# A change to a kernel

A Trainium2 kernel in Tile for eight cores. Each change is traced through the code before it is run; then its result is given, and at the end why.

## The inputs

From the reference program:

~~~python
kernel_name = 'mk_decoder_preln_d1_seqx_r8_5b6403'
~~~

The reference program's inputs, by name, type and shape, before any split over the cores:

~~~text
x: bfloat16 [32, 128, 128]
ctx_1024: bfloat16 [32, 77, 128]
L0_attn_Wq: bfloat16 [128, 128]
L0_attn_bq: bfloat16 [128]
L0_attn_Wk: bfloat16 [128, 128]
L0_attn_bk: bfloat16 [128]
L0_attn_Wv: bfloat16 [128, 128]
L0_attn_bv: bfloat16 [128]
L0_attn_Wp: bfloat16 [128, 128]
L0_attn_bp: bfloat16 [128]
L0_xattn_Wq: bfloat16 [128, 128]
L0_xattn_bq: bfloat16 [128]
L0_xattn_Wk: bfloat16 [128, 128]
L0_xattn_bk: bfloat16 [128]
L0_xattn_Wv: bfloat16 [128, 128]
L0_xattn_bv: bfloat16 [128]
L0_xattn_Wo: bfloat16 [128, 128]
L0_xattn_bo: bfloat16 [128]
L0_ffn_Wg: bfloat16 [128, 8]
L0_ffn_bg: bfloat16 [8]
L0_ffn_W1: bfloat16 [8, 128, 512]
L0_ffn_b1: bfloat16 [8, 512]
L0_ffn_W2: bfloat16 [8, 512, 128]
L0_ffn_b2: bfloat16 [8, 128]
L0_ffn_gamma: bfloat16 [128]
L0_ffn_beta: bfloat16 [128]
~~~

## The kernel

This version passes the check below.

~~~python
import numpy as np
import ml_dtypes
from contextlib import ExitStack
from concourse import bass, mybir
from concourse.libnrt import (
    PhysicalAddress,
    get_dma_mask_from_physical,
    logical_to_physical_core_id,
)
BF = mybir.dt.bfloat16
F32 = mybir.dt.float32
ACT = mybir.ActivationFunctionType
OP = mybir.AluOpType
AX = mybir.AxisListType
ET = mybir.EngineType
SHARD = ("core_a", "core_b", "hbm")
PSUM = bass.MemoryType.PSUM
NK = 77
VW = 56
SC = float(1.0 / np.sqrt(8.0))
def input_shard_spec():
    return {"x": (SHARD, None, None), "ctx_1024": (SHARD, None, None)}
def _consts():
    d = np.arange(128)
    inv = 1.0 / 10000.0 ** (np.arange(0, 8, 2, dtype=np.float32) / 8)
    fr = np.arange(128, dtype=np.float32)[None, :] * inv[(d % 8) // 2][:, None]
    cos = np.cos(fr)
    sin = np.sin(fr) * np.where(d % 2 == 0, -1.0, 1.0)[:, None]
    f32 = np.concatenate([cos, sin], axis=1).astype(np.float32)
    mask = np.zeros((128, 4, 128), np.float32)
    for j in range(4):
        mask[(d % 32) // 8 == j, j, :] = 1.0
    bf = np.concatenate([np.eye(128, dtype=np.float32), mask.reshape(128, 512)], axis=1)
    return f32, bf.astype(ml_dtypes.bfloat16)
def kernel(tc, ins, outs):
    nc = tc.nc
    out = outs[0]
    f32c, bfc = _consts()
    d_f32 = nc.inline_tensor(f32c, name="c_f32")
    d_bf = nc.inline_tensor(bfc, name="c_bf")
    P = lambda s: "L0_" + s
    with ExitStack() as ctx:
        cpool = ctx.enter_context(tc.tile_pool(name="const", bufs=1))
        wk = ctx.enter_context(tc.tile_pool(name="work", bufs=2))
        hp = ctx.enter_context(tc.tile_pool(name="hid", bufs=3))
        ps_s = ctx.enter_context(tc.tile_pool(name="ps_s", bufs=2, space=PSUM))
        ps_m = ctx.enter_context(tc.tile_pool(name="ps_m", bufs=3, space=PSUM))
        ps_w = ctx.enter_context(tc.tile_pool(name="ps_w", bufs=1, space=PSUM))
        ctx.enter_context(tc.manual_schedule())
        def ct(name, shape, dt=BF):
            return cpool.tile(shape, dt, name=name)
        def mps(shape, dt=F32):
            return ps_m.tile(shape, dt, name="mp", tag="mp")
        sp = nc.sync
        xb = ct("xb", [128, 4, 128])
        cb = ct("cb", [128, 640])
        cf = ct("cf", [128, 256], F32)
        ident = cb[:, 0:128]
        mask4 = cb[:, 128:640].rearrange("p (j t) -> p j t", j=4)
        cosT, sinT = cf[:, 0:128], cf[:, 128:256]
        ones = ct("ones", [128, 256])
        nc.vector.memset(ones[:], 1.0)
        nhalf = ct("nhalf", [128, 2], F32)
        nc.vector.memset(nhalf[:], -0.5)
        eps = ct("eps", [128, 1], F32)
        nc.vector.memset(eps[:], 1e-5)
        rows = ct("rows", [128, 10, 128])
        BQ, BK, BQS, BKS, BV, BP, CQ, CK, CV, CO = range(10)
        nc.gpsimd.memset(rows[:], 0.0)
        xv = ins["x"][:, :, :].rearrange("b t d -> t b d")
        sp.dma_start(out=xb[:, 0:2, :], in_=xv[:, 0:2, :])
        sp.dma_start(out=xb[:, 2:4, :], in_=xv[:, 2:4, :])
        sp.dma_start(out=cb[:], in_=d_bf[:, :])
        def loadw(name, key, eng=sp):
            t = ct(name, [128, 128])
            eng.dma_start(out=t[:], in_=ins[P(key)][:, :])
            return t
        def loadrow(i, key, eng=sp):
            eng.dma_start(out=rows[0:1, i, :], in_=ins[P(key)][None, :])
        wq = loadw("wq", "attn_Wq")
        wkk = loadw("wk", "attn_Wk")
        loadrow(BQ, "attn_bq")
        loadrow(BK, "attn_bk")
        sp.dma_start(out=cf[:], in_=d_f32[:, :])
        wv = loadw("wv", "attn_Wv")
        loadrow(BV, "attn_bv")
        cx = ct("cx", [NK, 4, 128])
        sp.dma_start(out=cx[:], in_=ins["ctx_1024"][:, :, :].rearrange("b k d -> k b d"))
        w2r = ct("w2r", [128, 4, 128])
        WK2, WV2, WQ2, WO2 = range(4)
        def loadx(i, key):
            sp.dma_start(out=w2r[:, i, :], in_=ins[P("xattn_" + key)][:, :])
        loadx(WK2, "Wk")
        loadx(WV2, "Wv")
        loadx(WQ2, "Wq")
        loadx(WO2, "Wo")
        loadrow(CK, "xattn_bk")
        loadrow(CV, "xattn_bv")
        wp = loadw("wp", "attn_Wp")
        loadrow(BP, "attn_bp")
        loadrow(CQ, "xattn_bq")
        loadrow(CO, "xattn_bo")
        xp = ct("xp", [128, 2, 2, 128])
        for p in range(2):
            sp.dma_start(
                out=xp[:, p],
                in_=ins["x"][2 * p : 2 * p + 2, :, :].flatten().rearrange("(t i d) -> t i d", i=2, d=128),
            )
        w1 = ct("w1", [128, 8, 512])
        wl = ct("wl", [128, 8, 512])
        wg = ct("wg", [128, 8])
        wgl = ct("wgl", [128, 8])
        w2 = ct("w2", [128, 8, 4, 128])
        b2 = ct("b2", [128, 2, 128])
        gam = ct("gam", [128, 128])
        bet = ct("bet", [128, 128])
        nc.gpsimd.memset(b2[:], 0.0)
        W1 = ins[P("ffn_W1")]
        sp.dma_start(out=wg[0:127, :], in_=ins[P("ffn_Wg")][0:127, :])
        sp.dma_start(out=wg[127:128, :], in_=ins[P("ffn_bg")][None, :])
        sp.dma_start(out=wgl[:], in_=ins[P("ffn_Wg")][127:128, :].to_broadcast([128, 8]))
        sp.dma_start(out=w1[0:127, :, :], in_=W1[:, 0:127, :].rearrange("e d h -> d e h"))
        sp.dma_start(out=w1[127:128, :, :], in_=ins[P("ffn_b1")][:, :].unsqueeze(0))
        sp.dma_start(
            out=wl[:], in_=W1[:, 127:128, :].rearrange("e o h -> o e h").to_broadcast([128, 8, 512])
        )
        sp.dma_start(
            out=w2[:], in_=ins[P("ffn_W2")][:, :, :].rearrange("e (c p) d -> p e c d", p=128)
        )
        for b in range(2):
            sp.dma_start(out=b2[8 * b : 8 * b + 8, b, :], in_=ins[P("ffn_b2")][:, :])
        sp.dma_start(out=gam[:], in_=ins[P("ffn_gamma")][None, :].to_broadcast([128, 128]))
        sp.dma_start(out=bet[:], in_=ins[P("ffn_beta")][None, :].to_broadcast([128, 128]))
        onesp = ct("onesp", [128, VW])
        nc.gpsimd.memset(onesp[:], 0.0)
        nc.gpsimd.memset(onesp[:, 24:32], 1.0)
        va = ct("va", [128, 4, 16, VW])
        vx = ct("vx", [NK, 4, 16, VW])
        for p in range(2):
            nc.vector.memset(va[:, 2 * p : 2 * p + 2], 0.0)
        xhb = [ct(f"xhb{p}", [128, 2, 128]) for p in range(2)]
        cbb = [ct(f"cbb{p}", [128, 128]) for p in range(2)]
        every = [ct(f"every{p}", [128, 8, 2, 128]) for p in range(2)]
        wsw = ct("wsw", [128, 2, 128])
        def swap(copy, dst, src):
            o = dst.rearrange("p (c s) -> p c s", s=2)
            v = src.rearrange("p (c s) -> p c s", s=2)
            copy(out=o[:, :, 0], in_=v[:, :, 1])
            copy(out=o[:, :, 1], in_=v[:, :, 0])
        def ln_moments(srcs, mv=None):
            n = len(srcs)
            st = wk.tile([128, n, 6], F32, name="st", tag=f"st{n}")
            if mv is None:
                mv = wk.tile([128, n, 2], F32, name="mv", tag=f"mv{n}", bufs=4)
            for i, src in enumerate(srcs):
                nc.vector.bn_stats(out=st[:, i, :], in_=src)
            for i in range(n):
                nc.vector.bn_aggr(out=mv[:, i, :], in_=st[:, i, :])
            return mv
        def ln_stats(srcs, into=None):
            n = len(srcs)
            mv = ln_moments(srcs, into and into[0])
            ve = wk.tile([128, n], F32, name="ve", tag=f"ve{n}")
            nc.vector.tensor_scalar(
                out=ve[:].unsqueeze(2), in0=mv[:, :, 1:2], scalar1=1e-5, scalar2=None, op0=OP.add
            )
            rs = into[1] if into else wk.tile([128, n], F32, name="rs", tag=f"rs{n}", bufs=4)
            nc.gpsimd.tensor_tensor(out=rs[:], in0=ve[:], in1=nhalf[:, 0:n], op=OP.pow)
            return mv, rs
        def ln_apply(dst, src, mv, rs, i=0):
            nc.vector.tensor_scalar(
                out=dst,
                in0=src,
                scalar1=mv[:, i, 0:1],
                scalar2=rs[:, i : i + 1],
                op0=OP.subtract,
                op1=OP.mult,
            )
        def turn(shape, dt=F32):
            return ps_w.tile(shape, dt, name="wps", tag="wps")
        wps = turn([128, 512])
        def warm(n, rhs=None):
            rhs = cb[:, 0:512] if rhs is None else rhs
            w = rhs.shape[-1]
            for _ in range(n):
                nc.tensor.matmul(wps[:, 512 - w : 512], ones[:, 0:128], rhs, start=True, stop=True)
        flat = lambda t: t.rearrange("p b t -> p (b t)")
        pself = [[ct(f"ps{b}{h}", [128, 8, 128]) for h in range(2)] for b in range(4)]
        pcross = [[ct(f"pc{b}{h}", [NK, 8, 128]) for h in range(2)] for b in range(4)]
        xhT = [ct(f"xhT{p}", [128, 2, 128]) for p in range(2)]
        comb = [ct(f"comb{p}", [128, 2, 8], F32) for p in range(2)]
        acc = [ct(f"acc{p}", [128, 2, 128], F32) for p in range(2)]
        xbt = [ct(f"xbt{p}", [128, 2, 128], F32) for p in range(2)]
        xh = [ct(f"xh{p}", [128, 2, 128], F32) for p in range(2)]
        q2m = [ct(f"q2m{b}", [128, 4, 128]) for b in range(4)]
        xn = [ct(f"xn{p}", [128, 2, 128]) for p in range(2)]
        xt = [ct(f"xt{p}", [128, 2, 128]) for p in range(2)]
        n2 = [ct(f"n2{b}", [128, 128]) for b in range(4)]
        t2 = [ct(f"t2{b}", [128, 128]) for b in range(4)]
        qk = ct("qk", [128, 2, 512])
        qm = ct("qm", [128, 4, 4, 128])
        def ln1(p):
            src = [xb[:, 2 * p + b, :] for b in range(2)]
            mv = ln_moments(src)
            lv = wk.tile([128, 2], F32, name="lv", tag="lv")
            nc.scalar.activation(out=lv[:].unsqueeze(2), in_=mv[:, :, 1:2], func=ACT.Ln, bias=eps[:])
            rs = wk.tile([128, 2], F32, name="rs", tag="rs2", bufs=4)
            nc.scalar.activation(out=rs[:], in_=lv[:], func=ACT.Exp, scale=-0.5)
            sts1[p] = src, mv, rs
        def ln1_apply(p):
            src, mv, rs = sts1[p]
            for b in range(2):
                ln_apply(xn[p][:, b, :], src[b], mv, rs, b)
        def tr1(p):
            pt = mps([128, 2, 128], BF)
            for b in range(2):
                nc.tensor.transpose(pt[:, b, :], xn[p][:, b, :], ident)
            nc.scalar.copy(out=xt[p][:], in_=pt[:])
        def proj(p):
            if p == 0:
                pq = ps_s.tile([128, 4, 256], F32, name="pq", tag="s")
                qs = [pq[:, i, :] for i in range(4)]
                halves = [pq[:, 0:2, :], pq[:, 2:4, :]]
            else:
                halves = [mps([128, 2, 256]) for _ in range(2)]
                qs = [h[:, i, :] for h in halves for i in range(2)]
            for i, (w, r) in enumerate(
                ((wq[:], BQ), (wkk[:], BK), (wsw[:, 0, :], BQS), (wsw[:, 1, :], BKS))
            ):
                nc.tensor.matmul(qs[i], rows[:, r, :], ones[:], start=True, stop=False)
                nc.tensor.matmul(qs[i], w, flat(xt[p][:]), start=False, stop=True)
            return halves
        def rope(p, pq, bs):
            n = len(bs)
            sl = slice(128 * bs[0], 128 * bs[-1] + 128)
            ta = wk.tile([128, 2, n, 128], BF, name="ta", tag=f"ta{n}")
            tb = wk.tile([128, 2, n, 128], BF, name="tb", tag=f"tb{n}")
            for t, i, cs in ((ta, 0, cosT), (tb, 1, sinT)):
                nc.vector.tensor_tensor(
                    out=t[:],
                    in0=pq[i][:, :, sl].rearrange("p i (b t) -> p i b t", b=n),
                    in1=cs.unsqueeze(1).unsqueeze(1).to_broadcast([128, 2, n, 128]),
                    op=OP.mult,
                )
            nc.vector.tensor_tensor(
                out=qk[:, :, 256 * p + sl.start : 256 * p + sl.stop], in0=ta[:].rearrange("p i b t -> p i (b t)"),
                in1=tb[:].rearrange("p i b t -> p i (b t)"), op=OP.add,
            )
            for b in bs:
                nc.vector.tensor_tensor(
                    out=qm[:, 2 * p + b],
                    in0=qk[:, 0:1, 256 * p + 128 * b : 256 * p + 128 * b + 128].to_broadcast([128, 4, 128]),
                    in1=mask4,
                    op=OP.mult,
                )
        def vself(p):
            pv = mps([128, 2, 128])
            for b in range(2):
                nc.tensor.matmul(pv[:, b, :], ones[:, 0:128], rows[:, BV, :], start=True, stop=False)
                nc.tensor.matmul(pv[:, b, :], xt[p][:, b, :], wv[:], start=False, stop=True)
            for b in range(2):
                nc.scalar.copy(out=va[:, 2 * p + b, :, 24:32], in_=pv[:, b, :].rearrange("p (h d) -> p h d", d=8))
        stile = {}
        def smm(i, hf):
            b = i % 4
            if i < 4:
                n, keys, q = 128, qk[:, 1, 128 * b : 128 * b + 128], qm[:, b]
            else:
                n, keys, q = NK, kx[:, b, :], q2m[b][:]
            s = ps_s.tile([128, 2, 512], F32, name="s", tag="s")
            for gg in range(2):
                g = 2 * hf + gg
                nc.tensor.matmul(
                    s[0:n, gg, :],
                    keys[32 * g : 32 * g + 32, :],
                    q[32 * g : 32 * g + 32, :, :].rearrange("p j t -> p (j t)"),
                    start=True,
                    stop=True,
                )
            stile[i, hf] = (s, n)
        def sexp(i, hf):
            s, n = stile.pop((i, hf))
            nc.scalar.activation(
                out=(pself if i < 4 else pcross)[i % 4][hf][:].rearrange("p h t -> p (h t)"),
                in_=s[0:n].rearrange("p a t -> p (a t)"),
                func=ACT.Exp,
                scale=SC,
            )
        def values(po, n, probs, vals):
            for j in range(4):
                for g in range(4):
                    h = 4 * g + j
                    lo = 24 - 8 * j
                    nc.tensor.matmul(
                        po[32 * g : 32 * g + 32, :],
                        onesp[0:n, lo : lo + 32] if vals is None else vals[:, h, lo : lo + 32],
                        probs[h // 8][:, h % 8, :],
                        start=j == 0,
                        stop=j == 3,
                    )
        ots = ct("ots", [128, 4, 128])
        otc = ct("otc", [128, 4, 128])
        sts = [None] * 8
        sts1 = {}
        po = {}
        def fill(ap, n):
            w = ap.shape[-1]
            for _ in range(n):
                nc.tensor.matmul(ap, ones[:, 0:128], cb[:, 0:w], start=True, stop=True)
        def dens(i):
            if i not in po:
                po[i] = mps([128, 2, 128])
            values(po[i][:, 1], 128 if i < 4 else NK, (pself if i < 4 else pcross)[i % 4], None)
        def vals(i):
            b = i % 4
            pv[i] = po[i][:, 0] if i < 7 else mps([128, 128])[:]
            if i < 4:
                values(pv[i], 128, pself[b], va[:, b])
            else:
                values(pv[i], NK, pcross[b], vx[:, b])
        span = ct("span", [128, 2, 8], F32)
        def norm_ln(i):
            lds[i] = wk.tile([128, 128], F32, name="ld", tag="ld")
            nc.scalar.activation(out=lds[i][:], in_=po[i][:, 1], func=ACT.Ln)
        def norm_exp(i):
            rcs[i] = wk.tile([128, 128], F32, name="rc", tag="rc")
            nc.scalar.activation(out=rcs[i][:], in_=lds.pop(i)[:], func=ACT.Exp, scale=-1.0)
        def norm_mul(i):
            ot = ots if i < 4 else otc
            nc.vector.tensor_tensor(out=ot[:, i % 4, :], in0=pv.pop(i), in1=rcs.pop(i)[:], op=OP.mult)
        def spans(i):
            o = po.pop(i) if i < 7 else po[i]
            for k, op in ((0, OP.max), (1, OP.min)):
                nc.vector.tensor_reduce(out=span[:, k, i : i + 1], in_=o[:, 1], axis=AX.X, op=op)
        def x1(i):
            if i not in xps:
                xps[i] = mps([128, 128])
            x = xps[i]
            nc.tensor.matmul(x[:], ident, xb[:, i, :], start=True, stop=False)
            nc.tensor.matmul(x[:], ones[:, 0:128], rows[:, BP, :], start=False, stop=False)
            nc.tensor.matmul(x[:], ots[:, i, :], wp[:], start=False, stop=True)
            sts[i] = ln_stats([x[:]])
        def x2(p, again=False):
            x = xps[4 + p] = wps[:, 256 * p : 256 * p + 256].rearrange("t (i d) -> t i d", i=2)
            for i in range(2):
                nc.tensor.matmul(x[:, i, :], ident, xp[:, p, i, :], start=True, stop=False)
                for bias in (BP, CO):
                    nc.tensor.matmul(x[:, i, :], ones[:, 0:128], rows[:, bias, :], start=False, stop=False)
                for o, w in ((ots, wp[:]), (otc, w2t[:, WO2, :])):
                    nc.tensor.matmul(
                        x[:, i, :], flat(o[:, 2 * p : 2 * p + 2])[:, i::2], w, start=False, stop=o is otc
                    )
            if p == 0:
                x2_stats(p, again)
        def x2_stats(p, again=False):
            x = xps[4 + p]
            sts[4 + p] = ln_stats([x[:, i, :] for i in range(2)], sts[4 + p] if again else None)
        def tr2(i):
            pts[i] = mps([128, 128], BF)
            nc.tensor.transpose(pts[i][:], n2[i][:], ident)
        def ap3(p):
            for i in range(2):
                ln_apply(xhb[p][:, i, 0:127], xps[4 + p][:, i, 0:127], *sts[4 + p], i)
        def tr3(p):
            pts[4 + p] = mps([128, 2, 128], BF)
            for i in range(2):
                nc.tensor.transpose(pts[4 + p][:, i, :], xhb[p][:, i, :], ident)
        def evac2(i):
            nc.scalar.copy(out=t2[i][:], in_=pts.pop(i)[:])
        def evac3(p):
            (nc.vector.tensor_copy if p == 0 else nc.scalar.copy)(out=xhT[p][:], in_=pts.pop(4 + p)[:])
        def rest(p):
            for i in range(2):
                ln_apply(xh[p][:, i, :], xps[4 + p][:, i, :], *sts[4 + p], i)
        def rest2(p):
            x = xps[4 + p]
            nc.vector.tensor_tensor(
                out=xbt[p][:], in0=x, in1=bet[:].unsqueeze(1).to_broadcast([128, 2, 128]), op=OP.add
            )
        lds = {}
        pv = {}
        rcs = {}
        xps = {}
        pts = {}
        pqs = {}
        def q2(i):
            pqs[i] = mps([128, 1, 128])
            nc.tensor.matmul(pqs[i][:, 0, :], rows[:, CQ, :], ones[:, 0:128], start=True, stop=False)
            nc.tensor.matmul(pqs[i][:, 0, :], w2t[:, WQ2, :], t2[i][:], start=False, stop=True)
        def mask2(i):
            nc.vector.tensor_tensor(
                out=q2m[i][:], in0=pqs.pop(i)[:].to_broadcast([128, 4, 128]), in1=mask4, op=OP.mult
            )
        gts = {}
        def gate_c(p):
            pl = mps([128, 2, 8])
            for b in range(2):
                nc.tensor.matmul(pl[:, b, :], xhT[p][:, b, :], wg[:], start=True, stop=True)
            lg = wk.tile([128, 2, 8], F32, name="lg", tag="lg")
            nc.vector.tensor_copy(out=lg[:], in_=pl[:])
            mx = wk.tile([128, 2, 8], F32, name="mx", tag="mx")
            for b in range(2):
                nc.vector.max(out=mx[:, b, :], in_=lg[:, b, :])
            lc = wk.tile([128, 2, 8], F32, name="lc", tag="lc")
            sel = wk.tile([128, 2, 8], F32, name="sel", tag="sel")
            sm = wk.tile([128, 2, 1], F32, name="sm", tag="sm")
            nc.vector.tensor_tensor(out=sm[:], in0=mx[:, :, 0:1], in1=mx[:, :, 1:2], op=OP.add)
            nc.vector.tensor_tensor(
                out=sel[:], in0=lg[:], in1=mx[:, :, 1:2].to_broadcast([128, 2, 8]), op=OP.is_ge
            )
            nc.vector.scalar_tensor_tensor(
                out=lc[:], in0=sm[:].to_broadcast([128, 2, 8]), scalar=-0.5, in1=lg[:], op0=OP.mult, op1=OP.add
            )
            gts[p] = lc, sel
        def gate_t(p):
            lc, sel = gts.pop(p)
            th = wk.tile([128, 2, 8], F32, name="th", tag="th")
            nc.scalar.activation(out=th[:], in_=lc[:], func=ACT.Tanh)
            nc.vector.scalar_tensor_tensor(
                out=th[:], in0=th[:], scalar=1.0, in1=sel[:], op0=OP.add, op1=OP.mult
            )
            nc.vector.tensor_scalar(out=comb[p][:], in0=th[:], scalar1=0.5, scalar2=None, op0=OP.mult)
            nc.vector.tensor_copy(
                out=cbb[p][:, 0:16], in_=comb[p][:].rearrange("p b e -> p (b e)")
            )
        def gate_b(p):
            pt = mps([128, 128], BF)
            nc.tensor.transpose(pt[:], cbb[p][:], ident)
            cT = wk.tile([128, 128], BF, name="cT", tag="cT")
            nc.vector.tensor_copy(out=cT[:], in_=pt[:])
            gts[p] = cT
        def gate_d(p):
            cT = gts.pop(p)
            pb = mps([128, 2, 128])
            nc.tensor.matmul(flat(pb[:]), cT[:], flat(b2[:]), start=True, stop=True)
            nc.vector.tensor_tensor(out=acc[p][:], in0=pb[:], in1=xh[p][:], op=OP.add)
        hts = {}
        ups = {}
        pys = {}
        def up_mm(p, e):
            if (p, e) not in ups:
                ups[p, e] = ps_s.tile([128, 4, 256], F32, name="hs", tag="s")
            s = ups[p, e]
            for c in range(4):
                nc.tensor.matmul(
                    s[:, c, :], w1[:, e, c * 128 : (c + 1) * 128], flat(xhT[p][:]), start=True, stop=True
                )
        def up_act(p, e):
            s = ups.pop((p, e))
            hts[p, e] = hp.tile([128, 4, 256], BF, name="hT", tag="hT")
            nc.scalar.activation(
                out=hts[p, e][:].rearrange("p c t -> p (c t)"),
                in_=s[:].rearrange("p c t -> p (c t)"),
                func=ACT.Gelu,
            )
        def up(p, e):
            up_mm(p, e)
            up_act(p, e)
        def last():
            hT = hts.pop((1, 7))
            for b in range(2):
                py = mps([128, 128])
                for c in range(4):
                    nc.tensor.matmul(
                        py[:], hT[:, c, 128 * b : 128 * b + 128], w2[:, 7, c, :], start=c == 0, stop=c == 3
                    )
                nc.vector.scalar_tensor_tensor(
                    out=acc[1][:, b, :], in0=py[:], scalar=comb[1][:, b, 7:8], in1=acc[1][:, b, :],
                    op0=OP.mult, op1=OP.add,
                )
            mv = ln_moments([acc[1][:, b, :] for b in range(2)])
            lv = wk.tile([128, 2], F32, name="lv", tag="lv")
            nc.scalar.activation(out=lv[:].unsqueeze(2), in_=mv[:, :, 1:2], func=ACT.Ln, bias=eps[:])
            rs = wk.tile([128, 2], F32, name="rs", tag="rs2", bufs=4)
            nc.scalar.activation(out=rs[:], in_=lv[:], func=ACT.Exp, scale=-0.5)
            scale_add(1, mv, rs)
        def down(p, e):
            hT = hts.pop((p, e))
            py = mps([128, 2, 128])
            for b in range(2):
                for c in range(4):
                    nc.tensor.matmul(
                        py[:, b, :],
                        hT[:, c, 128 * b : 128 * b + 128],
                        w2[:, e, c, :],
                        start=c == 0,
                        stop=c == 3,
                    )
            pys[p, e] = py
        def addto(p, e):
            py = pys.pop((p, e))
            for b in range(2):
                nc.vector.scalar_tensor_tensor(
                    out=acc[p][:, b, :],
                    in0=py[:, b, :],
                    scalar=comb[p][:, b, e : e + 1],
                    in1=acc[p][:, b, :],
                    op0=OP.mult,
                    op1=OP.add,
                )
        mine = [ct(f"mine{p}", [128, 2, 128]) for p in range(2)]
        def finish(p):
            scale_add(p, *ln_stats([acc[p][:, b, :] for b in range(2)]))
        def scale_add(p, mv, rs):
            z = wk.tile([128, 2, 128], F32, name="z", tag="z")
            for b in range(2):
                nc.vector.scalar_tensor_tensor(
                    out=z[:, b, :], in0=acc[p][:, b, :], scalar=mv[:, b, 0:1], in1=gam[:],
                    op0=OP.subtract, op1=OP.mult,
                )
            for b in range(2):
                nc.vector.scalar_tensor_tensor(
                    out=mine[p][:, b, :], in0=z[:, b, :], scalar=rs[:, b : b + 1], in1=xbt[p][:, b, :],
                    op0=OP.mult, op1=OP.add,
                )
        def send(p, cc):
            ev = every[p][:]
            for arm in tc.SwitchCoreId([ET.Pool]):
                rank = arm.logical % 8
                node = arm.node_id_4
                base = arm.logical - rank
                phys = [logical_to_physical_core_id(base + r, node, trn_type="TRN2") for r in range(8)]
                if rank == 0:
                    n = sum(bin(get_dma_mask_from_physical(phys[r], phys[0])).count("1") for r in range(1, 8))
                    if p == 0:
                        cc.wait_entry_barrier(synchronizes=[every[0][:], every[1][:]])
                    nc.gpsimd.tensor_copy(out=ev[:, 0], in_=mine[p][:])
                    cc.wait_inc(cc.sems[p], n, acquire=[ev])
                else:
                    pa = PhysicalAddress.from_phys(phys[0], node_id=node)
                    cc.remote_dma(
                        ev[:, rank],
                        mine[p][:],
                        remote_sem=cc.sems[p],
                        pid=pa.pnc,
                        routing_id=pa.rid,
                        dma_engine_mask=get_dma_mask_from_physical(phys[rank], phys[0]),
                    )
        def store(p):
            ov = out[:, :, :].flatten().rearrange("(r q t k) -> q t r k", r=8, q=2, t=128)
            nc.sync.dma_start(out=ov[p], in_=every[p][:].rearrange("t r i d -> t r (i d)"))
        def w1sub(e):
            nc.gpsimd.tensor_tensor(out=w1[0:127, e], in0=w1[0:127, e], in1=wl[0:127, e], op=OP.subtract)
        LIM = 1e17
        within = ct("within", [128, 2, 8])
        flag = ct("flag", [1, 1], mybir.dt.int32)
        def guard_cmp():
            for k, lim, op in ((0, LIM, OP.is_le), (1, 1.0 / LIM, OP.is_ge)):
                nc.vector.tensor_scalar(
                    out=within[:, k], in0=span[:, k], scalar1=lim, scalar2=None, op0=op
                )
        def guard_flag():
            pf = mps([1, 16])
            nc.tensor.matmul(
                pf[:], ones[:, 0:1], within[:].rearrange("p a b -> p (a b)"), start=True, stop=True
            )
            least = wk.tile([1, 1], F32, name="least", tag="least")
            nc.vector.tensor_reduce(out=least[:], in_=pf[:], axis=AX.X, op=OP.min)
            nc.vector.tensor_scalar(out=flag[:], in0=least[:], scalar1=127.5, scalar2=None, op0=OP.is_lt)
        gq = ct("gq", [128, 128])
        gkm = ct("gkm", [128, 4, 128])
        gv = ct("gv", [128, 16, VW])
        gx = ct("gx", [128, 128])
        gd = ct("gd", [128, 2, 4, 128], F32)
        gp = ct("gp", [128, 2, 4, 128])
        def safe_attention(n, q, k, v, probs, o):
            nc.vector.tensor_copy(out=gv[0:n], in_=v)
            nc.vector.tensor_tensor(
                out=gkm[:, :, 0:n], in0=k.to_broadcast([128, 4, n]), in1=mask4[:, :, 0:n], op=OP.mult
            )
            for hf in range(2):
                s = ups[0, hf][:].rearrange("p (a c) t -> p a (c t)", a=2)
                for gg in range(2):
                    g = 2 * hf + gg
                    nc.tensor.matmul(
                        s[:, gg, 0 : 4 * n],
                        q[32 * g : 32 * g + 32, :],
                        gkm[32 * g : 32 * g + 32, :, 0:n],
                        start=True,
                        stop=True,
                    )
                sv = s[:, :, 0 : 4 * n].rearrange("p a (j t) -> p a j t", j=4)
                mx = wk.tile([128, 2, 4, 1], F32, name="gm", tag="gm")
                nc.vector.tensor_reduce(out=mx[:, :, :, 0], in_=sv, axis=AX.X, op=OP.max)
                nc.vector.tensor_tensor(
                    out=gd[:, :, :, 0:n], in0=sv, in1=mx[:].to_broadcast([128, 2, 4, n]), op=OP.subtract
                )
                nc.scalar.activation(out=gd[:, :, :, 0:n], in_=gd[:, :, :, 0:n], func=ACT.Exp, scale=SC)
                den = wk.tile([128, 2, 4, 1], F32, name="gn", tag="gn")
                nc.vector.tensor_reduce(out=den[:, :, :, 0], in_=gd[:, :, :, 0:n], axis=AX.X, op=OP.add)
                nc.vector.reciprocal(out=den[:], in_=den[:])
                nc.vector.tensor_tensor(
                    out=gp[:, :, :, 0:n], in0=gd[:, :, :, 0:n], in1=den[:].to_broadcast([128, 2, 4, n]), op=OP.mult
                )
                pt = mps([128, 8, 128], BF)
                for h in range(8):
                    nc.tensor.transpose(pt[0:n, h, :], gp[:, h // 4, h % 4, 0:n], ident)
                nc.scalar.copy(out=probs[hf][:], in_=pt[0:n])
            po = mps([128, 1, 128])
            values(po[:, 0], n, probs, gv[0:n])
            nc.vector.tensor_copy(out=o, in_=po[:])
        def safe_batch(b):
            at = bass.ds(b * 128, 128)
            one = bass.ds(b, 1)
            nc.vector.tensor_copy(out=gq[:], in_=qk[:, 0, at])
            nc.vector.tensor_copy(out=gx[:], in_=xb[:, one, :])
            safe_attention(128, gq[:], qk[:, 1:2, at], va[:, one], pself[0], ots[:, one, :])
            nc.vector.tensor_copy(out=gq[:], in_=ots[:, one, :])
            x = mps([128, 128])
            nc.tensor.matmul(x[:], ident, gx[:], start=True, stop=False)
            nc.tensor.matmul(x[:], ones[:, 0:128], rows[:, BP, :], start=False, stop=False)
            nc.tensor.matmul(x[:], gq[:], wp[:], start=False, stop=True)
            ln_apply(n2[0][:], x[:], *ln_stats([x[:]]))
            tr2(0)
            evac2(0)
            q2(0)
            nc.vector.tensor_copy(out=gq[:], in_=pqs.pop(0)[:, 0, :])
            safe_attention(NK, gq[:], kx[:, one, :], vx[:, one], pcross[0], otc[:, one, :])
        nc.scalar.preload_act_table_set("natural_log_exp_and_others")
        warm(18, ones[:])
        ln1(0)
        ln1(1)
        ln1_apply(0)
        swap(nc.scalar.copy, wsw[:, 0, :], wq[:])
        swap(nc.scalar.copy, wsw[:, 1, :], wkk[:])
        swap(nc.gpsimd.tensor_copy, rows[:, BQS, :], rows[:, BQ, :])
        swap(nc.gpsimd.tensor_copy, rows[:, BKS, :], rows[:, BK, :])
        tr1(0)
        ln1_apply(1)
        warm(1)
        pq0 = proj(0)
        nc.gpsimd.memset(vx[:], 0.0)
        for p in range(2):
            nc.gpsimd.memset(xhb[p][:, :, 127:128], 1.0)
            nc.gpsimd.memset(cbb[p][:], 0.0)
        rope(0, pq0, [0])
        tr1(1)
        vself(0)
        pq1 = proj(1)
        rope(0, pq0, [1])
        smm(0, 0)
        sexp(0, 0)
        rope(1, pq1, [0, 1])
        warm(2)
        smm(0, 1)
        sexp(0, 1)
        vself(1)
        smm(1, 0)
        w2t = ct("w2t", [128, 4, 128])
        cxt = ct("cxt", [128, 4, NK])
        kx = ct("kx", [128, 4, NK])
        def ctx_w():
            pt = turn([128, 4, 128], BF)
            for i in range(4):
                nc.tensor.transpose(pt[:, i, :], w2r[:, i, :], ident)
            nc.vector.tensor_copy(out=w2t[:], in_=pt[:])
        def ctx_t():
            pt = turn([128, 4, 80], BF)
            for b in range(4):
                nc.tensor.transpose(pt[:, b, 0:NK], cx[:, b, :], ident[0:NK, 0:NK])
            nc.vector.tensor_copy(out=cxt[:], in_=pt[:, :, 0:NK])
        def ctx_k():
            pk = turn([128, 4, NK])
            nc.tensor.matmul(
                pk[:], rows[:, CK, :], ones[:, 0:NK].unsqueeze(1).to_broadcast([128, 4, NK]), start=True, stop=False
            )
            nc.tensor.matmul(pk[:], w2t[:, WK2, :], cxt[:], start=False, stop=True)
            nc.vector.tensor_copy(out=kx[:], in_=pk[:])
        def ctx_v(bs):
            n = len(bs)
            pv = turn([NK, n, 128])
            for k, b in enumerate(bs):
                nc.tensor.matmul(pv[:, k, :], ones[:, 0:NK], rows[:, CV, :], start=True, stop=False)
                nc.tensor.matmul(pv[:, k, :], cxt[:, b, :], w2t[:, WV2, :], start=False, stop=True)
            nc.vector.tensor_copy(
                out=vx[:, bs[0] : bs[-1] + 1, :, 24:32], in_=pv[:].rearrange("p b (h d) -> p b h d", d=8)
            )
        ctx_w()
        for i in range(1, 9):
            dens(i - 1)
            if i < 7:
                vals(i - 1)
            if 3 <= i <= 6:
                q2(i - 3)
                mask2(i - 3)
            if 2 <= i <= 5:
                ln_apply(n2[i - 2][:], xps[i - 2][:], *sts[i - 2])
            if i < 8:
                smm(i, 1)
                sexp(i, 0)
            if i == 1:
                xps[0] = mps([128, 128])
                fill(xps[0][:], 5)
            norm_ln(i - 1)
            norm_exp(i - 1)
            if i == 8:
                ups[0, 0] = ps_s.tile([128, 4, 256], F32, name="hs", tag="s")
                vals(7)
                break
            if i == 7:
                vals(6)
            norm_mul(i - 1)
            if i == 7:
                ap3(0)
            spans(i - 1)
            sexp(i, 1)
            if i < 7:
                if i > 2:
                    wps = turn([128, 512])
                    warm(1)
                smm(i + 1, 0)
            if i == 6:
                x2(0)
            if 2 <= i <= 5:
                tr2(i - 2)
                evac2(i - 2)
            if i <= 4:
                x1(i - 1)
            if i == 7:
                po[7] = mps([128, 2, 128])
                fill(flat(po[7][:]), 2)
            if i == 1:
                ctx_t()
            if i == 2:
                ctx_k()
            if i in (3, 4):
                ctx_v([2 * i - 6, 2 * i - 5])
            if i == 5:
                warm(2)
            if i == 2:
                nc.gpsimd.tensor_tensor(out=wg[0:127], in0=wg[0:127], in1=wgl[0:127], op=OP.subtract)
            for e in {3: (0,), 4: (1,), 5: (2, 3), 6: (), 7: (4, 5)}.get(i, ()):
                w1sub(e)
        fill(ups[0, 0][:].rearrange("p c t -> p (c t)")[:, 0:512], 1)
        tr3(0)
        evac3(0)
        fill(ups[0, 0][:].rearrange("p c t -> p (c t)")[:, 0:512], 1)
        nc.scalar.preload_act_table_set("gelu_and_others")
        spans(7)
        guard_cmp()
        up_mm(0, 0)
        guard_flag()
        norm_mul(7)
        up_mm(0, 1)
        unsafe = nc.values_load(flag[0:1, 0:1], min_val=0, max_val=1)
        with tc.If(unsafe != 0):
            nc.scalar.preload_act_table_set("natural_log_exp_and_others")
            with tc.For_i(0, 4, 1) as b:
                safe_batch(b)
            x2(0, True)
            ap3(0)
            tr3(0)
            evac3(0)
            up_mm(0, 0)
            up_mm(0, 1)
            nc.scalar.preload_act_table_set("gelu_and_others")
        gate_c(0)
        x2(1)
        up_act(0, 0)
        rest(0)
        gate_t(0)
        up_act(0, 1)
        x2_stats(1)
        for e in range(6, 8):
            w1sub(e)
        up(0, 2)
        gate_b(0)
        rest2(0)
        down(0, 0)
        gate_d(0)
        up(0, 3)
        addto(0, 0)
        down(0, 1)
        addto(0, 1)
        ap3(1)
        rest(1)
        rest2(1)
        up(0, 4)
        for p in range(2):
            nc.gpsimd.memset(every[p][:], 0.0)
        down(0, 2)
        addto(0, 2)
        seq = [(0, e) for e in range(8)] + [(1, e) for e in range(8)]
        with tc.collective(
            replica_groups=[list(range(8))], shared_outs=[every[0][:], every[1][:]], sems=2
        ) as cc:
            for i in range(3, 15):
                if i + 2 < 16:
                    up(*seq[i + 2])
                if i == 7:
                    gate_b(1)
                down(*seq[i])
                addto(*seq[i])
                if i == 3:
                    tr3(1)
                    evac3(1)
                if i == 4:
                    gate_c(1)
                if i == 5:
                    gate_t(1)
                if i == 7:
                    gate_d(1)
                if i == 7:
                    finish(0)
                if i == 8:
                    send(0, cc)
                    store(0)
            nc.scalar.preload_act_table_set("natural_log_exp_and_others")
            last()
            send(1, cc)
        store(1)
~~~

## The check

Each version is built for the chip and then run in the instruction-level simulator with its race detector on. The run must end, and the outputs must be finite and agree with the reference within bounds. A version can fail by a data race, a semaphore race, a deadlock, NaN or inf, wrong values, a read of memory that it has not written, or a refusal by the build. The simulator fills memory that was never written with NaN and refuses most reads of bytes that still belong to an earlier tile. Tile gives a tile its slot at its first write; tiles of one tag take their slots in the order in which the code first writes them, while other ready work may be reordered; a deadlock over slots is found when the kernel is built. The race detector takes semaphore waits and drains, with what follows from them, as order. Queue order serves between TensorE's matmuls and transposes, except in the row-tile case below; on another engine it does not order a compute instruction's write after an earlier compute instruction's read, whatever the distance. It also counts as data races, when nothing orders them, two engines on one PSUM bank and 32-partition quadrant, reads included; two matmuls from different row tiles of one tiling mode into one bank and quadrant; and two Pool instructions in which different Q7 cores both read or both write the same 16 partitions, the cores being counted from each operand's start partition. A wait on an engine's compute instruction covers its earlier compute instructions. Most reads of SBUF or PSUM bytes last written under another tensor's name are refused, padding included.

## Change 1, to the kernel above

~~~diff
--- before.py
+++ after.py
@@ -433,7 +433,7 @@
             cT = gts.pop(p)
             pb = mps([128, 2, 128])
             nc.tensor.matmul(flat(pb[:]), cT[:], flat(b2[:]), start=True, stop=True)
-            nc.vector.tensor_tensor(out=acc[p][:], in0=pb[:], in1=xh[p][:], op=OP.add)
+            nc.vector.tensor_tensor(out=acc[p][:], in0=pb[:], in1=acc[p][:], op=OP.add)
         hts = {}
         ups = {}
         pys = {}
@@ -494,7 +494,7 @@
                     out=acc[p][:, b, :],
                     in0=py[:, b, :],
                     scalar=comb[p][:, b, e : e + 1],
-                    in1=acc[p][:, b, :],
+                    in1=(xh if e == 0 else acc)[p][:, b, :],
                     op0=OP.mult,
                     op1=OP.add,
                 )
@@ -731,16 +731,17 @@
                 nc.gpsimd.tensor_tensor(out=wg[0:127], in0=wg[0:127], in1=wgl[0:127], op=OP.subtract)
             for e in {3: (0,), 4: (1,), 5: (2, 3), 6: (), 7: (4, 5)}.get(i, ()):
                 w1sub(e)
-        fill(ups[0, 0][:].rearrange("p c t -> p (c t)")[:, 0:512], 1)
+        spare = ups[0, 0][:].rearrange("p c t -> p (c t)")[:, 0:512]
+        fill(spare, 1)
+        spans(7)
+        guard_cmp()
         tr3(0)
         evac3(0)
-        fill(ups[0, 0][:].rearrange("p c t -> p (c t)")[:, 0:512], 1)
         nc.scalar.preload_act_table_set("gelu_and_others")
-        spans(7)
-        guard_cmp()
+        fill(spare, 1)
+        norm_mul(7)
+        guard_flag()
         up_mm(0, 0)
-        guard_flag()
-        norm_mul(7)
         up_mm(0, 1)
         unsafe = nc.values_load(flag[0:1, 0:1], min_val=0, max_val=1)
         with tc.If(unsafe != 0):
@@ -758,26 +759,26 @@
         x2(1)
         up_act(0, 0)
         rest(0)
+        up_act(0, 1)
         gate_t(0)
-        up_act(0, 1)
+        up(0, 2)
+        down(0, 0)
+        addto(0, 0)
         x2_stats(1)
         for e in range(6, 8):
             w1sub(e)
-        up(0, 2)
+        up(0, 3)
+        down(0, 1)
         gate_b(0)
+        addto(0, 1)
         rest2(0)
-        down(0, 0)
-        gate_d(0)
-        up(0, 3)
-        addto(0, 0)
-        down(0, 1)
-        addto(0, 1)
         ap3(1)
         rest(1)
         rest2(1)
         up(0, 4)
         for p in range(2):
             nc.gpsimd.memset(every[p][:], 0.0)
+        gate_d(0)
         down(0, 2)
         addto(0, 2)
         seq = [(0, e) for e in range(8)] + [(1, e) for e in range(8)]
~~~

### Trace

1. Hunks in order.
   - `gate_d`: `in1` becomes `acc[p]` instead of `xh[p]`; the buffers are `acc`, `pb` (tag "mp"), `cT` and `b2`.
   - `addto`: `in1` becomes `xh[p]` when `e == 0`, otherwise `acc[p]`.
   - Tail of attention: `spare` names the first 512 columns of `ups[0, 0]`. `spans(7)` and `guard_cmp()` now precede `tr3(0)`, the second `fill` comes after `evac3(0)`, and `norm_mul(7)` and `guard_flag()` precede `up_mm(0, 0)`.
   - Batch pair 0 of the FFN: `up_act(0, 1)` precedes `gate_t(0)`. `up(0, 2)`, `down(0, 0)` and `addto(0, 0)` come early, `gate_b(0)` sits between `down(0, 1)` and `addto(0, 1)`, and `gate_d(0)` falls just before `down(0, 2)`.

2. Does `spans(7)` read written bytes when moved? It reads `po[7][:, 1]`, written by `dens(7)` at i = 8. `guard_cmp` reads all 8 columns of `span`, and column 7 is written just before it. This order holds.

3. Do the three "mp" slots suffice there? Live at `tr3(0)` are `po[7]` (last access `spans(7)`), `pv[7]` (last access `norm_mul(7)`) and `pts[4]` (released by `evac3(0)`). `pf` in `guard_flag` is the next tile of the tag and takes the slot of `po[7]`, whose readers `norm_ln(7)` and `spans(7)` are already issued. There is no cycle.

4. Is `spare` overwritten wrongly? Both fills and `up_mm(0, 0)` are TensorE writes to one tile. `up_mm` starts each column block with `start=True`, so fill contents vanish before `up_act(0, 0)`. Harmless.

5. Tag "s" (2 slots) and "hT" (3 slots), pair 0. `up_act(0, 0)` and `up_act(0, 1)` take hT slots 0 and 1 and free the PSUM tiles. `up(0, 2)` takes the third hT slot. `down(0, 0)` reads slot 0 before `up(0, 3)` needs it, and `down(0, 1)` reads slot 1 before `up(0, 4)`. No wait points backwards in the code.

6. Pair 0 through the accumulator. `rest(0)` writes both halves of `xh[0]`, and `gate_t(0)` writes `comb[0]`. `addto(0, 0)` computes py·comb + `xh[0]` into `acc[0]` for b = 0 and 1: this is the first write, complete. `addto(0, 1)` adds. `gate_d(0)` then computes `pb + acc[0]`, adding the combined bias. `gts[0]` holds `cT` from `gate_b(0)` by then. "mp" holds at most `pys[0, 1]` beside the transpose tile. Pair 0 keeps its sum in a different order.

7. Does pair 1 get the same order? The loop over i still has `if i == 7: gate_d(1)` and was not edited. `seq` places (1, e) at index 8 + e.
   - i = 3: `addto(0, 3)`, `tr3(1)`, `evac3(1)`.
   - i = 4, 5: `gate_c(1)`, `gate_t(1)`.
   - i = 7: `gate_b(1)`, `down(0, 7)`, `addto(0, 7)`, then `gate_d(1)`.
   - i = 8: `down(1, 0)`, `addto(1, 0)`.
   - i = 14: `addto(1, 6)`; afterwards `last()` does e = 7.

   So `gate_d(1)` is issued one trip before `addto(1, 0)`.

8. Who writes `acc[1]` before `gate_d(1)` reads `in1=acc[p][:]`? `acc = [ct(f"acc{p}", ...)]` only makes the tile; no memset touches it. Writers are `gate_d(1)`, `addto(1, e)` for e = 0 to 6, and `last()`. `rest(1)` writes `xh[1]`, not `acc[1]`. The guarded branch names no `acc`. Since `gate_d(1)` is the first access, all 2 × 128 fp32 per partition of its second input are unwritten. The const pool has one slot per name, so no earlier contents lie there under this name.

9. What would follow if the read went on? Memory never written holds NaN, so `gate_d(1)` would store `pb` + NaN in `acc[1]`. `addto(1, 0)` then takes `in1` from `xh[1]` and overwrites both halves, discarding the NaN and the bias term of pair 1. The output would then be finite but short of the combined `ffn_b2` term for pair 1. The read itself comes first in either case.

10. Operand legality of the altered instructions: `gate_d` has one PSUM input (`pb`) and one SBUF input, and `addto` likewise. The Trainium skill's PSUM page allows VectorE at most one tensor input from PSUM, so this rule is kept.

11. Weighing: the slot and order changes for pair 0 close. The fault at `gate_d(1)` is met on every core and every schedule, because the first reader of `acc[1]` is ahead of its first other writer in the code, and Tile keeps that order since both access `acc[1]`. The forecast is a refused read of unwritten memory; NaN on the way is the nearest other label, and the lost bias would only show if neither were noticed.

Verdict before the run: it reads memory that it has not written, or goes out of bounds (chance of passing: 3 in 100).

### Result

The version read memory that it had not written, or went out of bounds.

~~~text
concourse.bass_interp.WorkerFailure: Worker process crashed during simulation: 1 (exit code 1), 2 (exit code 1), 3 (exit code 1), 4 (exit code 1), 5 (exit code 1), 6 (exit code 1), 7 (exit code 1), 8 (exit code 1)
Worker 1 raised RuntimeError: Attempt to read data for sbuf tensor acc1_211 (id: 59) accessed memory that's uninitialized
(The other workers' errors are in this exception's `raised`, and on stderr.)
~~~

## Trying a fix

Step 8 names this fault: `acc1_211` is `acc[1]`, and worker 1's refused read is `in1=acc[p][:]` of `gate_d(1)` at i = 7. A repair must let `addto(1, 0)` write both halves first; moving `gate_d(1)` to i = 8 does so and keeps the new order.

~~~diff
--- before.py
+++ after.py
@@ -800,5 +800,5 @@
                 if i == 5:
                     gate_t(1)
-                if i == 7:
+                if i == 8:
                     gate_d(1)
                 if i == 7:
~~~

At i = 8 `addto(1, 0)` fills both halves of `acc[1]` from `xh[1]`, then `gate_d(1)` adds `pb` once, and `addto(1, 1)` follows at i = 9. `cT` from `gate_b(1)` stays live one trip longer, within its two slots. Tag "mp" holds `pys[1, 0]` and `pb` at most, in three slots. `finish(0)` touches only `acc[0]`. The remaining risk is a fault in the moved pair 0 code that the refusal hid; the order there appears closed. Chance of passing: 94 in 100.

The patched version passed the check.

The run confirms that with `gate_d(1)` in trip 8 the outputs agree and no race or deadlock is reported; the patched version was not run on a chip. The patch cures the fault, since the bias term now joins a written sum, and in pair 1, as in pair 0, `addto` for e = 0 now comes before `gate_d`. It gives up no part of the change. The "must" in the try is too strict: `gate_d(1)` could also stay in trip 7 as the first writer, if for pair 1 it read `xh[1]` and `addto(1, 0)` read `acc[1]`, at the price of the new order for that pair.

## Why change 1 failed

The rule that decides the case is the check's own: most reads of memory that the version has not written are refused, this one by VectorE in `gate_d(1)` among them. Before the change `gate_d` was the initialiser of `acc[p]` and took `in1=xh[p][:]`, which `rest(p)` had written. Its place ahead of `addto(p, 0)` was therefore right for both pairs, in the loop too.

A chip would be harmed (not run): by the code, `gate_d(1)` would add leftover bytes, and `addto(1, 0)` would then overwrite `acc[1]` from `xh[1]`, losing the combined `ffn_b2` term of pair 1 whatever those bytes were.

The trace in hindsight. The cause was reached before the run: steps 7 and 8 decided it, by placing the calls in their trips and listing the writers of `acc[1]`. That list recounts correctly, and so does its count of 2 × 128 unwritten fp32 per partition.

The patched version keeps the moved guard lines and the pair 0 order of steps 2 to 6, and its pass agrees with those steps, though a pass does not show which slot a tile took. Step 9's finite result with a lost bias remains not run, resting on the code alone.

To carry over. When a change moves a buffer's initialising write from one helper to another, list every call of both helpers for each index, including calls inside loops the diff leaves alone, and check that the new initialiser comes first each time.
